# A change to a kernel

A Trainium2 kernel in raw Bass. Each change is traced through the code before it is run; then its result is given, and at the end why.

## The inputs

From the reference program:

~~~python
kernel_name = 'mk_flamingo_gated_d1_seqx_r4_ab3ac4'
~~~

The reference program's inputs, by name, type and shape:

~~~text
x: float32 [4, 512, 512]
ctx_2048: float32 [4, 512, 512]
g_xattn: float32 [1]
g_ffn: float32 [1]
L0_ffn_Wg: float32 [512, 8]
L0_ffn_w1: float32 [8, 512, 2048]
L0_ffn_w2: float32 [8, 2048, 512]
~~~

## The kernel

This version passes the check below. Parts that the changes do not touch are left out, as marked.

~~~python
from contextlib import ExitStack
import concourse.bass as bass
from concourse import mybir
F32 = mybir.dt.float32
F16 = mybir.dt.float16
BF16 = mybir.dt.bfloat16
I32 = mybir.dt.int32
ALU = mybir.AluOpType
ACT = mybir.ActivationFunctionType
X = mybir.AxisListType.X
P = 128
B, T, D = 4, 512, 512
E, F = 8, 2048
S = B * T
C = 640
MT = T // P
NT = S // P
KD = D // P
NF = F // P
NS = C // P
WIDE = 512
FULL = WIDE // P
REST = C - WIDE
PART = 32
PARTS = REST // PART
# ... lines 26 to 33 left out
JC = KD * MT
GROUPS = ((0, 8), (8, 12), (12, 16))
W1_TILES = (0, 1, 3, 7)
NORMS = ((0, 4), (4, 8), (8, 12), (12, 15), (15, 16))
FIRST_KEPT = 6
W_TOP = 32.0
NORM_TOP = 1024.0
W_LEAST = 2.0 ** -100
NORM_LEAST = 2.0 ** -60
# ... lines 43 to 49 stand in the diff
def alone(eng, sem):
    eng.sem_inc(sem, 1)
class Chain:
    def __init__(self, eng, sem, base, steps):
        self.eng, self.sem, self.base, self.steps, self.n = eng, sem, base, steps, 0
    def step(self, ins):
        ins.then_inc(self.sem, 1)
        self.n += 1
        self.eng.wait_ge(self.sem, self.base + self.n)
    def end(self):
        assert self.n == self.steps, (self.n, self.steps)
def build(nc, x, ctx_in, g_xattn, g_ffn, wg, w1, w2, out, xsplit, lists):
    with ExitStack() as stack:
        def sb(name, shape, dt):
            return stack.enter_context(nc.sbuf_tensor(name, shape, dt))
# ... lines 65 to 75 left out
        lists_t = lists.rearrange("(e s p) c -> e p s c", p=P, s=NS)
# ... lines 77 to 80 left out
        w1_split = sb("w1_split", [P, 2, KD, F], F16)
# ... lines 82 to 86 left out
        w2_split = cut(0, 32, F16).rearrange("p (h f d) -> p h f d", h=2, f=NF)
        hidden = cut(32, 32, F16).rearrange("p (h f c) -> p h f c", h=2, f=NF)
        hidden_rest = cut(64, 8, F16).rearrange("p (h f r c) -> p h f r c", h=2, r=PARTS, f=NF)
        rest_rows = cut(64, 8, F16).rearrange("p (h n) -> p h n", h=2)[:, :, 0:NF * PART]
        xT = cut(72, 10, F16).rearrange("p (j c) -> p j c", j=2 * KD)
        x_slots = cut(82, 10, F16).rearrange("p (s c) -> p s c", s=NS)
        acc = cut(92, 10).rearrange("p (s d) -> p s d", s=NS)
# ... lines 94 to 98 left out
        xn_split = cut(80, 8, F16).rearrange("p (m h d) -> p m h d", m=MT, h=2)
        xnT = cut(88, 8).rearrange("p (m k t) -> p m k t", m=MT, k=KD)
        logits, prob, chosen, pos = (
# ... lines 102 to 119 left out
        ident16 = sb("ident16", [P, P], F16)
        before = sb("before", [P, P], F16)
        ones16 = sb("ones16", [P, P], F16)
        ones32 = sb("ones32", [P, P], F32)
        lower_e = sb("lower_e", [P, E, E], F32)
        slot_iota = sb("slot_iota", [P, C], F16)
        wg_sb = sb("wg_sb", [P, KD, E], F32)
# ... lines 127 to 129 left out
        tanhs = sb("tanhs", [P, 2], F32)
# ... lines 131 to 139 left out
        unread = sb("unread", [P, 2, D], BF16)
        shift = sb("shift", [P, NT], F32)
        std_b = sb("std_b", [P, NT], F32)
        std2_b = sb("std2_b", [P, NT], F32)
        rstd_b = sb("rstd_b", [P, NT], F32)
        squares = sb("squares", [P, 2], F32)
        chosen16 = sb("chosen16", [P, NT, E], F16)
        loads = sb("loads", [P, E], I32)
# ... lines 148 to 154 stand in the diff
        unused = sb("unused", [P, 2, NT], F32)
        zeros = sb("zeros", [P, 2 * E * C // P], F32)
        here_gates = sb("here_gates", [P, 2, NT, E], F32)
        entries = sb("entries", [P, NS, 2], F32)
        slot_now = sb("slot_now", [P, NT], F32)
        found = sb("found", [P, NS, 3], F32)
        empty = sb("empty", [P, NS], F32)
# ... lines 162 to 168 stand in the diff
        top1 = sb("top1", [P, NF], F32)
        top2 = sb("top2", [P, KD], F32)
        peak = sb("peak", [P, 2], F32)
        spare = sb("spare", [P, 2], F32)
        peak_all = sb("peak_all", [P, 2], F32)
        unit = sb("unit", [P, 2], F32)
        w_scale = sb("w_scale", [P, 2], F32)
        w_unscale = sb("w_unscale", [P, 2], F32)
        above = cut(40, 4).rearrange("p (i e f) -> p i e f", i=NT, e=E)
        equal = cut(44, 4).rearrange("p (i e f) -> p i e f", i=NT, e=E)
        mm1 = [ps(f"mm1_{i}", [P, 2, 512], F32) for i in range(2)]
        mm2 = [ps(f"mm2_{i}", [P, D], F32) for i in range(2)]
        marks_ps = ps("marks_ps", [P, 512], F32)
        xT_ps = ps("xT_ps", [P, 2 * KD, P], F16)
        def products(f):
            return mm1[0][:, f % 2, :]
        rest1 = mm1[1][:, 0, :].rearrange("p (f c) -> p f c", f=NF)
        rest1_flat = mm1[1][:, 0, :]
        rest_turns = xT_ps[:, :, :].rearrange("p (h j) t -> p h j t", h=2)
        rest2 = mm1[1][:, 1, :]
        rest_idle = mm1[0][:, 0, 0:E]
        turn_xs = [mm1[0][:, i, :].rearrange("p (k t) -> p k t", k=KD) for i in range(2)]
        turn_ns = [mm1[1][:, i, :].rearrange("p (k t) -> p k t", k=KD) for i in range(2)]
        prod = [mm2[0][:, :], mm2[1][:, :]]
        rest_columns = cut(64, 8, F16).rearrange("p (h n) -> p h n", h=2)
        w2_rows = cut(0, 32, F16).rearrange("p (h n) -> p h n", h=2)
# ... lines 195 to 202 left out
        def logits_of(g):
            return late_logit_ps if g == 2 else logit_ps
        def xqT_of(b):
            return xqT[b % 2].rearrange("p (m k t) -> p m k t", m=MT, k=KD)
        xT_banks = [xT_ps, mm2[0][:, :].bitcast(F16).rearrange("p (j t) -> p j t", j=2 * KD)]
        spare_ps = xT_ps[:, :, :].rearrange("p j t -> p (j t)").bitcast(F32)
        logit_ps = spare_ps[:, 0:NT * E].rearrange("p (i e) -> p i e", i=NT)
        tops_ps = spare_ps[0:JC, NT * E:NT * E + P]
        spread_ps = spare_ps[:, NT * E + P:NT * E + P + JC]
        place_ps = mm1[0][:, 0, 0:(NT + 1) * E].rearrange("p (i e) -> p i e", i=NT + 1)
# ... lines 213 to 215 left out
        late_logit_ps = mm1[0][:, 1, 0:NT * E].rearrange("p (i e) -> p i e", i=NT)
        def first_onehot(i):
            if i < FIRST_KEPT:
                return cut(32, 8, F16)[:, i * C:(i + 1) * C]
            return cut(48, 16, F16)[:, (i - FIRST_KEPT) * C:(i - FIRST_KEPT + 1) * C]
        found_ps = marks_ps[:, 0:NS * 3].rearrange("p (s c) -> p s c", s=NS)
        names = """consts_in gains_in w1_in0 w1_in1 w1_in2 w1_in3 w2_in0 w2_in1
        w2_in2 w2_in3 rows_out split_out const_base ident_ready consts tanh_ready prep
# ... lines 224 to 231 stand in the diff
        q = {n: sem(n) for n in names}
        x_in = [sem(f"x_in{b}") for b in range(B)]
        ctx_in_sem = [sem(f"ctx_in{b}") for b in range(B)]
        w1_in = [q[f"w1_in{k}"] for k in range(KD)]
        w2_in = [q[f"w2_in{k}"] for k in range(KD)]
        x_upped = [sem(f"x_upped{b}") for b in range(B)]
        xq_ready = [sem(f"xq_ready{b}") for b in range(B)]
        c_upped = [sem(f"c_upped{b}") for b in range(B)]
        c_ready = [sem(f"c_ready{b}") for b in range(B)]
        split_ready = [sem(f"split_ready{b}") for b in range(B)]
        x_got = [sem(f"x_got{s}") for s in range(NS)]
# ... lines 243 to 249 stand in the diff
        def _(sp):
            for b in range(B):
                sp.dma_start(x_all[:, b * MT:(b + 1) * MT, :], x_t[:, b * MT:(b + 1) * MT, :]).then_inc(x_in[b], 16)
                sp.dma_start(ctx[b].rearrange("p (k n) -> p k n", k=KD), ctx_t[b]).then_inc(ctx_in_sem[b], 16)
            def first_w1():
                for k in range(KD):
                    sp.dma_start(w1_stage[:, k, :], w1_t[0, :, k, :]).then_inc(w1_in[k], 16)
            def first_w2():
# ... lines 258 to 275 left out
            def turn_slots(n):
                sp.wait_ge(q["mm1_done"], n * NF)
                alone(sp, q["sp_passed"])
                for s in range(NS):
# ... lines 280 to 303 left out
            sp.dma_start_transpose(xT[:, :, FULL * P:NS * P], x_slots[:, FULL, :]).then_inc(xT_in[FULL], 16)
# ... lines 305 to 317 left out
        def _(pool):
            for t, v in ((eps4, 4.0 * EPS), (eps_row, 4.0 * D * D * EPS), (unit448, 1.0 / FP8_MAX), (ident32, 0.0), (ones32, 1.0), (ident16, 0.0),
                         (before, 0.0), (ones16, 1.0), (lower_e, 0.0), (spare, 0.0), (zeros, 0.0)):
                last = nc.gpsimd.memset(t[:], v)
            last.then_inc(q["const_base"], 1)
            pool.wait_ge(q["const_base"], 1)
            for t in (ident32, ident16):
                last = nc.gpsimd.affine_select(out=t[:, :], in_=t[:, :], compare_op=ALU.not_equal, fill=1.0, base=0,
                                               pattern=[[-1, P]], channel_multiplier=1)
                if t is ident32:
                    last.then_inc(q["ident_ready"], 1)
# ... lines 329 to 338 left out
            nc.gpsimd.iota(marks[:, :, 0], [[P, NT]], base=1, channel_multiplier=1,
                           allow_small_or_imprecise_dtypes=True).then_inc(q["consts"], 1)
            pool.dma_start(wg_sb[:, :, :], wg_t).then_inc(q["consts_in"], 16)
            pool.dma_start(lists_flat, zeros[:, :]).then_inc(q["zeros_in"], 16)
            def by_blocks(b, scales):
                parts = ctx[b].rearrange("p (j n) -> p j n", n=P)
                return nc.gpsimd.tensor_tensor(parts, parts, scales.unsqueeze(2).broadcast_to([P, JC, P]), ALU.mult)
# ... lines 346 to 351 left out
            def rows_up(b, h):
                pool.wait_ge(q["x_up_ready"], b + 1)
                half = xq[b % 2][:, 2 * h * D:(2 * h + 2) * D].rearrange("p (j n) -> p j n", n=P)
                scales = x_up[:, b, 2 * h * KD:(2 * h + 2) * KD].unsqueeze(2).broadcast_to([P, 2 * KD, P])
                nc.gpsimd.tensor_tensor(half, half, scales, ALU.mult).then_inc(x_upped[b], 1)
            def rows_down(b, ms):
                for m in ms:
                    pool.wait_ge(q["x_rounded"], 2 * b + m // 2 + 1)
                    tile = xq[b % 2][:, m * D:(m + 1) * D].rearrange("p (j n) -> p j n", n=P)
                    scales = x_deq[:, b, m * KD:(m + 1) * KD].unsqueeze(2).broadcast_to([P, KD, P])
                    nc.gpsimd.tensor_tensor(tile, tile, scales, ALU.mult).then_inc(xq_ready[b], 1)
            def low_rows(b, h):
                half = slice(2 * h, 2 * h + 2)
                pool.wait_ge(q["xn_hi"], 2 * b + h + 1)
                nc.gpsimd.tensor_tensor(xn_split[:, half, 1, :], xn[:, half, :], xn_split[:, half, 0, :],
                                        ALU.subtract).then_inc(split_ready[b], 1)
# ... lines 368 to 378 left out
            def weight_peak(j, n):
                pool.wait_ge(q[f"peak{j + 1}_in"], n)
                alone(pool, q["pool_passed"])
                nc.gpsimd.partition_all_reduce(peak_all[:, j:j + 1], peak[:, j:j + 1], P,
                                               bass.bass_isa.ReduceOp.max).then_inc(q[f"peak{j + 1}_out"], 1)
            def gather_x(n, first=False):
                pool.wait_ge(q["idx_ready"], n + 1)
                if not first:
                    for s in range(NS):
                        pool.wait_ge(xT_in[s], 16 * n)
                alone(pool, q["pool_passed"])
                for s in range(NS):
# ... lines 391 to 393 left out
            def gather_acc():
                for s in range(NS):
                    pool.indirect_dma_start(
                        acc[:, s, :], None, out_rows,
                        bass.IndirectOffsetOnAxis(ap=row_next[:, s:s + 1], axis=0)).then_inc(acc_got[s], 16)
            def scatter(e, s):
                pool.wait_ge(q["combined"], e * NS + ORDER.index(s) + 2)
                alone(pool, q["pool_passed"])
                pool.indirect_dma_start(
# ... lines 403 to 409 stand in the diff
            pool.wait_ge(q["zeros_in"], 16)
            pool.wait_ge(q["notes_ready"], 1)
            pool.wait_ge(q["rows_out"], 16 * B)
            gather_acc()
            for i in range(NT):
                for w in range(2):
                    need(pool, q["mm1_done"], min(NF, note_after(2 * i + w)))
                    pool.indirect_dma_start(
# ... lines 418 to 426 stand in the diff
                for s in ORDER[1:]:
                    scatter(e, s)
                for s in range(NS):
                    pool.wait_ge(rows_back[s], 16 * e + 16)
                    alone(pool, q["pool_passed"])
                gather_acc()
            for s in ORDER:
                scatter(E - 1, s)
            for s in range(NS):
                pool.wait_ge(rows_back[s], 16 * E)
        @block.tensor
        def _(pe):
# ... lines 439 to 447 left out
            def turn_x(b, ms=range(MT)):
                for m in ms:
# ... lines 450 to 452 left out
                    for k in range(KD):
                        mm = pe.transpose(turn_xs[m % 2][:, k, :], xq[b % 2][:, (m * KD + k) * P:(m * KD + k + 1) * P],
                                          ident32[:, :])
                    mm.then_inc(q["xT_turned"], 1)
            def attend(b, ms=range(MT)):
                for m in ms:
# ... lines 459 to 462 left out
                    for k in range(KD):
                        mm = pe.matmul(prod[i % len(prod)], xqT_of(b)[:, m, k, :], ctx[b][:, k * T:(k + 1) * T],
                                       start=(k == 0), stop=(k == KD - 1))
                    mm.then_inc(q["prod_done"], 1)
            def turn_norm(b, ms=range(MT)):
                for m in ms:
                    i = b * MT + m
                    pe.wait_ge(q["xn_ready"], i + 1)
                    need(pe, q["xnT_ready"], i - 1)
                    for k in range(KD):
                        mm = pe.transpose(turn_ns[m % 2][:, k, :], xn[:, m, k * P:(k + 1) * P], ident32[:, :])
                    mm.then_inc(q["xnT_turned"], 1)
            def router(b, ms=range(MT)):
                for m in ms:
                    i = b * MT + m
                    g = group_of(i)
                    if g == 2:
                        pe.wait_ge(q["xqT_ready"], NT)
                    else:
                        pe.wait_ge(q["c_kept"], B)
                        need(pe, q["logits_read"], min(g, 2))
                    pe.wait_ge(q["xnT_ready"], i + 1)
                    if i == 0:
                        pe.wait_ge(q["consts_in"], 16)
                    bank = mm1[0][:, 1, :] if g >= 2 else spare_ps
                    for k in range(KD):
                        mm = pe.matmul(bank[:, i * E:(i + COPIES) * E], xnT[:, m, k, :],
                                       wg_sb[:, k, :].unsqueeze(1).broadcast_to([P, COPIES, E]),
                                       start=(k == 0), stop=(k == KD - 1), skip_group_check=True)
                    mm.then_inc(q["logits_done"], 1)
            def gram(j, k):
                pe.wait_ge((w1_in, w2_in)[j][k], 16)
                need(pe, q["sums_read"], j)
                data = (w1_stage[:, k, :], w2_stage[:, WF * k:WF * (k + 1), :].rearrange("p f d -> p (f d)"))[j]
                tops = data.bitcast(BF16).rearrange("p (c t) -> p c t", t=2)[:, :, 1]
                for c in range(NF):
                    piece = tops[:, c * P:(c + 1) * P]
                    mm = pe.matmul(gram_ps, piece, piece, start=(k == 0 and c == 0), stop=(k == KD - 1 and c == NF - 1),
                                   skip_group_check=True)
                mm.then_inc(q["grammed"], 1)
            def sums(j):
                pe.wait_ge(q["squared"], j + 1)
                pe.matmul(sums_ps, ones32[:, :], squares[:, j:j + 1], start=True, stop=True,
                          skip_group_check=True).then_inc(q["summed"], 1)
            def place(g):
                pe.wait_ge(q["chosen_ready"], g + 1)
                if g == 0:
                    pe.wait_ge(q["xqT_ready"], NT)
                else:
                    pe.wait_ge(q["place_read"], g)
                for j in range(*GROUPS[g]):
                    pe.matmul(place_ps[:, j, :], before[:, :], chosen16[:, j, :], start=(j == 0), stop=False,
                              skip_group_check=True)
                    mm = pe.matmul(place_ps[:, j + 1:NT + 1, :], ones16[:, :],
                                   chosen16[:, j:j + 1, :].broadcast_to([P, NT - j, E]), start=False,
                                   stop=(j == NT - 1), skip_group_check=True)
                mm.then_inc(q["placed"], 1)
            def find_rows(i0, i1):
                for i in range(i0, i1):
                    pe.wait_ge(q["onehot_ready"], i + 1)
                    if i == 0:
                        pe.wait_ge(q["sums_read"], 2)
                    for s in range(NS):
# ... lines 526 to 539 stand in the diff
                    pe.wait_ge(xT_in[s - 2], 16)
                for j in range(2 * KD):
                    mm = pe.transpose(into[:, j, :], x_slots[:, s, j * P:(j + 1) * P], ident16[:, :])
                mm.then_inc(q["turned_slots"], 1)
            turn_tops(0)
            spread_tops(0)
            turn_tops(1)
            spread_tops(1)
            gram(0, 0)
# ... lines 549 to 581 left out
            router(0, [0, 1, 2])
            turn_norm(1, [1])
            turn_x(3, [1])
            router(0, [3])
            attend(3, [0])
            turn_norm(1, [2])
            router(1, [0])
            turn_norm(1, [3])
            router(1, [1, 2, 3])
            turn_x(3, [2])
            attend(3, [1, 2])
            turn_norm(2, [0])
            turn_x(3, [3])
# ... lines 595 to 603 stand in the diff
            router(3, [0])
            turn_norm(3, [2])
            router(3, [1])
            place(1)
            turn_norm(3, [3])
            router(3, [2, 3])
# ... lines 610 to 616 stand in the diff
            turn_slots(3, xT_banks[1])
            PASSES = ((0, 0), (0, 1), (1, 0))
            def first_rest(c):
                with nc.tensor.Fori(0, NF) as f:
                    for k in range(KD):
                        for wh, xh in PASSES:
                            pe.matmul(rest1_flat[:, bass.ds(f * PART, PART)], w1_split[:, wh, k, bass.ds(f * P, P)],
                                      xT[:, xh * KD + k, bass.ds(c * PART + WIDE, PART)],
                                      start=(k == 0 and wh + xh == 0), stop=(k == KD - 1 and wh == 1))
            def second_rest(f, first):
                for hh, wh in PASSES:
                    pe.matmul(rest2, rest_columns[:, hh, bass.ds(f * P, P)], w2_rows[:, wh, bass.ds(f * D, D)],
                              start=(first and hh + wh == 0), stop=(hh == 1), skip_group_check=True)
            def first_rows():
                wide = F // PARTS
                for k in range(KD):
                    for wh, xh in PASSES:
                        for g in range(PARTS):
                            mm = pe.matmul(rest1_flat[PART * g:PART * (g + 1), :], xT[:, xh * KD + k, WIDE:WIDE + PART],
                                           w1_split[:, wh, k, wide * g:wide * (g + 1)],
                                           start=(k == 0 and wh + xh == 0), stop=(k == KD - 1 and wh == 1))
                return mm
            def turn_rows():
                for hh in range(2):
                    for j in range(NF // PARTS):
                        mm = pe.transpose(rest_turns[:, hh, j, :], rest_rows[:, hh, P * j:P * (j + 1)], ident16[:, :])
                return mm
            def second(e, s, last, first=0, end=NF, extra=None):
                if first == 0:
                    pe.wait_ge(q["combined"], e * NS + (1 if s < 2 else ORDER.index(s - 2) + 2))
                for f in range(first, end):
# ... lines 648 to 650 left out
                    for hh, wh in PASSES:
                        mm = pe.matmul(mm2[s % 2][:, :], hidden[:, hh, f, s * P:(s + 1) * P], w2_split[:, wh, f, :],
                                       start=(f == 0 and hh + wh == 0), stop=(f == NF - 1 and hh == 1))
                if end == NF:
                    mm.then_inc(q["mm2_done"], 1)
# ... lines 656 to 659 left out
            def no_rest(e, last):
# ... lines 661 to 666 left out
                second(e, 1, last)
            def some_rest(e, last):
                pe.wait_ge(q["rest_lo"], e * PARTS + 1)
                first_rows().then_inc(q["rest_first"], 1)
                second(e, 1, last, 0, NF // 2)
                pe.wait_ge(q["rest_lo"], e * PARTS + 2)
                turn_rows().then_inc(q["rest_turned"], 1)
            def small_rest(e, last):
# ... lines 675 to 677 left out
                second(e, 1, last, NF // 2, NF)
                pe.wait_ge(q["rest_kept"], e + 1)
                for j in range(NF // PARTS):
                    for hh, wh in PASSES:
                        for g in range(PARTS):
                            f = g * (NF // PARTS) + j
                            mm = pe.matmul(rest2[PART * g:PART * (g + 1), :], hidden_rest[:, hh, f, 0, :],
                                           w2_split[:, wh, f, :], start=(j == 0 and hh + wh == 0),
                                           stop=(j == NF // PARTS - 1 and hh == 1))
                mm.then_inc(q["rest2_done"], 1)
            def large_rest(e, last):
                with nc.tensor.Fori(1, PARTS) as c:
                    pe.wait_ge(q["rest_lo"], e * PARTS + c + 1)
                    alone(pe, q["pe_passed"])
                    first_rest(c)
                    end_loop("rest_more")
                second(e, 1, last, NF // 2, NF)
# ... lines 695 to 700 left out
            def expert(e, last):
                for s in range(FULL):
                    pe.wait_ge(xT_in[s], 16 * e + 16)
                for f in range(NF):
                    pe.wait_ge(q["hidden_done"], e * NF + f + 1)
                    for k in range(KD):
                        for wh, xh in PASSES:
# ... lines 708 to 711 left out
                            mm = pe.matmul(products(f), w1_split[:, wh, k, f * P:(f + 1) * P], xT[:, xh * KD + k, 0:WIDE],
                                           start=(k == 0 and wh + xh == 0), stop=(k == KD - 1 and wh == 1))
                    mm.then_inc(q["mm1_done"], 1)
                    if f == 1:
                        load = pe.value_load(loads[0:1, bass.ds(e, 1)], min_val=0, max_val=S)
                second(e, 0, last)
                pe.wait_ge(xT_in[FULL], 16 * e + 16)
                with pe.If(load <= WIDE):
                    no_rest(e, last)
                with pe.Else():
                    some_rest(e, last)
                    with pe.If(load <= WIDE + PART):
                        small_rest(e, last)
                    with pe.Else():
                        large_rest(e, last)
                second(e, 2, last)
                second(e, 3, last)
            pe.wait_ge(q["loads_ready"], 1)
# ... lines 730 to 733 left out
        def _(act):
# ... lines 735 to 748 left out
            def centre(b):
                act.wait_ge(q["var1"], b + 1)
                need(act, q["xT_turned"], (b - 1) * MT)
                for m in range(MT):
                    last = nc.scalar.activation(xq[b % 2][:, m * D:(m + 1) * D], x_tile(b, m), ACT.Identity,
                                                bias=mv[:, b % 2, m, 0:1], scale=-1.0)
                last.then_inc(q["centred"], 1)
            def by_parts(b, ms, scales):
                for j in range(ms[0] * KD, (ms[-1] + 1) * KD):
                    last = nc.scalar.activation(xq[b % 2][:, j * P:(j + 1) * P], xq[b % 2][:, j * P:(j + 1) * P], ACT.Copy,
                                                scale=scales[:, b, j:j + 1])
                return last
# ... lines 761 to 768 left out
            def context_by_blocks(b, scales):
                for j in range(JC):
                    block = ctx[b][:, j * P:(j + 1) * P]
                    last = nc.scalar.activation(block, block, ACT.Copy, scale=scales[:, b, j:j + 1])
                return last
# ... lines 774 to 792 left out
            def gain():
                act.wait_ge(q["gains_in"], 32)
                nc.scalar.activation(tanhs[:, 0:1], gains[:, 0:1], ACT.Tanh, scale=-1.0)
                nc.scalar.activation(tanhs[:, 1:2], gains[:, 1:2], ACT.Tanh).then_inc(q["tanh_ready"], 1)
# ... lines 797 to 806 left out
            def normalise(b, ms):
                for m in ms:
# ... lines 809 to 812 left out
                    need(act, q["xnT_turned"], (b - 1) * MT + m + 1)
                    nc.scalar.activation(xn[:, m, :], x_tile(b, m), ACT.Identity, bias=shift[:, i:i + 1],
                                         scale=rstd_b[:, i:i + 1]).then_inc(q["xn_ready"], 1)
            def copy_norm(b, ms):
                for m in ms:
                    need(act, q["logits_done"], (b - 1) * MT + m + 1)
                    act.wait_ge(q["xnT_turned"], b * MT + m + 1)
                    nc.scalar.activation(xnT[:, m, :, :], turn_ns[m % 2], ACT.Copy).then_inc(q["xnT_ready"], 1)
# ... lines 821 to 825 left out
            def keep_logits(g):
                tiles = slice(*GROUPS[g])
                act.wait_ge(q["logits_done"], GROUPS[g][1])
                nc.scalar.activation(logits[:, tiles, :], logits_of(g)[:, tiles, :], ACT.Copy).then_inc(q["logits_read"], 1)
            def exponents():
                act.wait_ge(q["exp_in"], 1)
                nc.scalar.activation(prob[:, :, :], prob[:, :, :], ACT.Exp).then_inc(q["exp_out"], 1)
# ... lines 833 to 836 left out
            act.dma_start(gains[:, 0:1], g_xattn.unsqueeze(0).broadcast_to([P, 1])).then_inc(q["gains_in"], 16)
            act.dma_start(gains[:, 1:2], g_ffn.unsqueeze(0).broadcast_to([P, 1])).then_inc(q["gains_in"], 16)
# ... lines 839 to 950 left out
            def expert(e, last):
# ... lines 952 to 973 left out
                if not last:
                    for s in range(KD):
                        split_w1(e + 1, s)
            with nc.scalar.Fori(0, E - 1) as e:
                expert(e, False)
            expert(E - 1, True)
        @block.vector
        def _(dve):
# ... lines 982 to 988 stand in the diff
                return x_all[:, b * MT + m, :]
            def over(ap, n):
                return ap.unsqueeze(len(ap.shape)).broadcast_to(list(ap.shape) + [n])
            def blocks(ap):
                return ap.rearrange("p (j d) -> p j d", d=P)
            def inverse_root(var, twice_root, work, result):
                prep.step(V.reciprocal(work, twice_root))
                prep.step(V.scalar_tensor_tensor(work, var, EPS, work, ALU.add, ALU.mult))
                prep.step(V.scalar_tensor_tensor(work, twice_root, 0.25, work, ALU.mult, ALU.add))
                prep.step(V.reciprocal(result, work))
            prep = Chain(dve, q["prep"], 0, None)
            def row_stats(b):
                dve.wait_ge(x_in[b], 16)
                need(dve, q["var1"], b)
                for m in range(MT):
                    last = V.bn_stats(bn[:, m, :], x_tile(b, m))
                prep.step(last)
                need(dve, q["centred"], b - 1)
                for m in range(MT):
                    last = V.bn_aggr(mv[:, b % 2, m, :], bn[:, m, :])
                last.then_inc(q["var1"], 1)
# ... lines 1010 to 1030 left out
            def context_most(b):
# ... lines 1032 to 1035 left out
                V.tensor_tensor(c_most_diag, ident32[0:JC, 0:JC], c_most[:, 0:1].broadcast_to([JC, JC]),
# ... lines 1037 to 1053 left out
            def snap_to(data, mag):
                prep.step(V.scalar_tensor_tensor(data, mag, SNAP_MIN, data, ALU.max, ALU.add))
            def snap_back(data, mag):
                return V.scalar_tensor_tensor(data, mag, SNAP_MIN, data, ALU.max, ALU.subtract)
# ... lines 1058 to 1066 left out
            def residual(b, ms=range(MT)):
                for m in ms:
# ... lines 1069 to 1071 left out
                    V.scalar_tensor_tensor(x_tile(b, m), prod[(b * MT + m) % len(prod)], tanhs[:, 0:1], x_tile(b, m),
                                           ALU.mult, ALU.add,
# ... lines 1074 to 1078 left out
            def norm_scale(g):
# ... lines 1080 to 1083 left out
                prep.step(V.scalar_tensor_tensor(std2_b[:, tiles], row_square[:, tiles], D * EPS, std2_b[:, tiles], ALU.add,
                                                 ALU.mult))
                prep.step(V.scalar_tensor_tensor(std2_b[:, tiles], std_b[:, tiles], 0.25 / D, std2_b[:, tiles], ALU.mult,
                                                 ALU.add))
                prep.step(V.reciprocal(rstd_b[:, tiles], std2_b[:, tiles]))
                V.tensor_tensor(shift[:, tiles], neg_mean[:, tiles], rstd_b[:, tiles], ALU.mult).then_inc(q["norm_scale"], 1)
            def low_rows(b, h):
                half = slice(2 * h, 2 * h + 2)
                dve.wait_ge(q["xn_hi"], 2 * b + h + 1)
                V.tensor_tensor(xn_split[:, half, 1, :], xn[:, half, :], xn_split[:, half, 0, :],
                                ALU.subtract).then_inc(split_ready[b], 1)
# ... lines 1095 to 1098 left out
            def first_scale(j):
# ... lines 1100 to 1104 left out
                prep.step(V.tensor_scalar(u.bitcast(I32), u.bitcast(I32), float(HALF_BIAS), None, ALU.add))
                prep.step(V.tensor_scalar(u.bitcast(I32), u.bitcast(I32), EXPONENT, None, ALU.bitwise_and))
                V.tensor_scalar(w_unscale[:, j:j + 1], u, 1.0 / NORM_TOP, None, ALU.mult)
# ... lines 1108 to 1114 left out
            def w_scales(n, j, steps):
                ch = Chain(dve, q["scaling"], steps, SCALE_STEPS)
                dve.wait_ge(q[f"peak{j + 1}_out"], n)
                u = unit[:, j:j + 1]
                ch.step(V.tensor_scalar(u, peak_all[:, j:j + 1], W_LEAST, None, ALU.max))
                ch.step(V.tensor_scalar(u.bitcast(I32), u.bitcast(I32), EXPONENT, None, ALU.bitwise_and))
                V.tensor_scalar(w_unscale[:, j:j + 1], u, 1.0 / W_TOP, None, ALU.mult)
                ch.step(V.reciprocal(w_scale[:, j:j + 1], u))
                V.tensor_scalar(w_scale[:, j:j + 1], w_scale[:, j:j + 1], W_TOP, None,
                                ALU.mult).then_inc(q[f"scale{j + 1}_ready"], 1)
                ch.end()
# ... lines 1126 to 1130 left out
            def peak_w2(n, k):
                dve.wait_ge(w2_in[k], 16 * n + 16)
                return V.tensor_reduce(top2[:, k:k + 1], w2_stage[:, WF * k:WF * (k + 1), :].rearrange(
                    "p f d -> p (f d)"), X, ALU.max, apply_absolute_value=True)
            def low_w1(n, k):
# ... lines 1136 to 1140 left out
                V.scalar_tensor_tensor(w1_split[:, 1, k, :], w1_stage[:, k, :], w_scale[:, 0:1], w1_split[:, 0, k, :],
                                       ALU.mult, ALU.subtract).then_inc(q["w1_lo"], 1)
            def choose(g):
                i0, i1 = GROUPS[g]
                n, tiles = i1 - i0, slice(i0, i1)
                dve.wait_ge(q["logits_read"], g + 1)
# ... lines 1147 to 1150 left out
                mine, other = over(logit, E), logit.unsqueeze(2).broadcast_to([P, n, E, E])
                lower = lower_e[:, :, :].unsqueeze(1).broadcast_to([P, n, E, E])
                prep.step(V.tensor_tensor(above[:, tiles], other, mine, ALU.subtract))
                prep.step(V.scalar_tensor_tensor(equal[:, tiles], above[:, tiles], 0.0, lower, ALU.is_equal, ALU.mult))
                prep.step(V.scalar_tensor_tensor(above[:, tiles], above[:, tiles], 0.0, equal[:, tiles], ALU.is_gt, ALU.add))
                prep.step(V.tensor_reduce(chosen[:, tiles, :], above[:, tiles], X, ALU.add))
                V.tensor_scalar(chosen16[:, tiles, :], chosen[:, tiles, :], 2.0, None,
                                ALU.is_lt).then_inc(q["chosen_ready"], 1)
                prep.step(V.tensor_scalar(chosen[:, tiles, :], chosen[:, tiles, :], 2.0, None, ALU.is_lt))
            def first_places(g):
                tiles = slice(*GROUPS[g])
                dve.wait_ge(q["placed"], g + 1)
                prep.step(V.scalar_tensor_tensor(slot_now[:, tiles], place_ps[:, tiles, 0], float(C), chosen[:, tiles, 0],
                                                 ALU.is_lt, ALU.mult))
                V.scalar_tensor_tensor(slot_now[:, tiles], place_ps[:, tiles, 0], 1.0, slot_now[:, tiles], ALU.add,
                                       ALU.mult).then_inc(q["place_read"], 1)
                dve.wait_ge(q["place_read"], g + 1)
            def first_onehots(i0, i1):
                for i in range(i0, i1):
# ... lines 1170 to 1174 left out
                    V.tensor_scalar(first_onehot(i), slot_iota[:, :], slot_now[:, i:i + 1], None,
                                    ALU.is_equal).then_inc(q["onehot_ready"], 1)
            def first_rows():
                dve.wait_ge(q["found_done"], NT)
                V.tensor_scalar(row_next[:, :], found_ps[:, :, 0], -1.0, 0.0, ALU.add, ALU.max).then_inc(q["idx_ready"], 1)
                prep.step(V.tensor_scalar(empty[:, :], found_ps[:, :, 0], 0.0, SKIP, ALU.is_equal, ALU.mult))
                V.scalar_tensor_tensor(back_next[:, :], found_ps[:, :, 0], -1.0, empty[:, :], ALU.add,
                                       ALU.add).then_inc(q["rows_found"], 1)
            def places():
                dve.wait_ge(q["place_read"], len(GROUPS))
                prep.step(V.scalar_tensor_tensor(chosen[:, :, :], place_ps[:, 0:NT, :], float(C), chosen[:, :, :],
                                                 ALU.is_lt, ALU.mult))
                prep.step(V.scalar_tensor_tensor(codes[:, :, :], place_ps[:, 0:NT, :], 1.0,
                                                 first_code[:, :].unsqueeze(1).broadcast_to([P, NT, E]), ALU.add, ALU.add))
                prep.step(V.tensor_tensor(codes[:, :, :], codes[:, :, :], chosen[:, :, :], ALU.mult))
            def powers():
                prep.step(V.tensor_reduce(row_a[:, :], logits[:, :, :], X, ALU.max))
                V.tensor_tensor(prob[:, :, :], logits[:, :, :], over(row_a[:, :], E), ALU.subtract).then_inc(q["exp_in"], 1)
            def gates():
                dve.wait_ge(q["exp_out"], 1)
                prep.step(V.tensor_reduce(row_a[:, :], prob[:, :, :], X, ALU.add))
                prep.step(V.reciprocal(row_a[:, :], row_a[:, :]))
# ... lines 1197 to 1204 stand in the diff
                prep.step(V.tensor_tensor(code_of[:, 1, :], code_of[:, 1, :], code_of[:, 0, :], ALU.subtract))
                for w in range(2):
                    here = here_gates[:, w, :, :]
                    prep.step(V.tensor_tensor(here, codes[:, :, :], over(code_of[:, w, :], E), ALU.is_equal))
                    prep.step(V.tensor_tensor(here, here, prob[:, :, :], ALU.mult))
                    V.tensor_reduce(notes[:, w, :, 1], here, X, ALU.add)
# ... lines 1211 to 1235 stand in the diff
            row_root(0)
            context_most(0)
            row_max(0)
            context_scales(0)
            row_scales(0)
            row_stats(1)
            context_top(1)
            row_stats(2)
# ... lines 1244 to 1314 left out
            choose(1)
            low_rows(3, 0)
            first_onehots(6, 7)
            first_places(1)
            first_onehots(7, 12)
            low_rows(3, 1)
            choose(2)
            powers()
# ... lines 1323 to 1333 stand in the diff
                    dve.wait_ge(q["hidden_hi"], e * NF + f + 1)
                    V.scalar_tensor_tensor(hidden[:, 1, f, 0:WIDE], products(f), 0.0, hidden[:, 0, f, 0:WIDE],
                                           ALU.max, ALU.subtract).then_inc(q["hidden_done"], 1)
                    dve.wait_ge(q["w2_hi"], e * NF + f + 1)
                    V.scalar_tensor_tensor(w2_split[:, 1, f, :], w2_stage[:, f, :], w_scale[:, 1:2],
                                           w2_split[:, 0, f, :], ALU.mult, ALU.subtract).then_inc(q["w2_lo"], 1)
                    if not last:
                        ins = peak_w1(n, f)
# ... lines 1342 to 1345 left out
                def combine(s):
                    dve.wait_ge(q["mm2_done"], e * FULL + s + 1)
                    V.scalar_tensor_tensor(acc[:, s, :], mm2[s % 2][:, :], gate_now[:, s:s + 1], acc[:, s, :],
                                           ALU.mult, ALU.add).then_inc(q["combined"], 1)
                def low_rest(c):
                    dve.wait_ge(q["rest_hi"], e * PARTS + c + 1)
                    V.scalar_tensor_tensor(rest_piece(1, c), rest1, 0.0, rest_piece(0, c),
                                           ALU.max, ALU.subtract).then_inc(q["rest_lo"], 1)
                def combine_rest():
                    dve.wait_ge(q["rest2_done"], e + 1)
                    ch = Chain(dve, q["rest_sum"], e * PARTS, PARTS)
                    ch.step(V.scalar_tensor_tensor(acc[:, FULL, :], rest2, gate_rest[:, 1:2], acc[:, FULL, :],
                                                   ALU.mult, ALU.add))
                    for g in range(PARTS):
                        ins = V.scalar_tensor_tensor(acc[0:PART, FULL, :], rest2[PART * g:PART * (g + 1), :],
                                                     gate_rest[0:PART, 0:1], acc[0:PART, FULL, :], ALU.mult, ALU.add)
                        if g < PARTS - 1:
                            ch.step(ins)
                        else:
                            ins.then_inc(q["combined"], 1)
                    ch.end()
                    dve.wait_ge(q["combined"], e * NS + ORDER.index(FULL) + 2)
# ... lines 1368 to 1384 stand in the diff
                    read_list(n)
                for c in range(1, PARTS):
                    low_rest(c)
                if not last:
                    peak_w2(n, 2)
                    peak_w2(n, 3).then_inc(q["peaked"], 1)
                    dve.wait_ge(q["peaked"], e * 2 + 2)
                    w_peak(n, 1)
                combine(1)
                combine_rest()
                if not last:
# ... lines 1396 to 1398 left out
                if not last:
                    w_scales(n, 1, e * 2 * SCALE_STEPS + SCALE_STEPS)
# ... lines 1401 to 1407 left out
def kernel(**inputs):
# ... lines 1409 to 1418 left out
    args.append(nc.dram_tensor("x_split", (S, 2 * D), F16, kind="Internal").ap())
# ... lines 1420 to 1422 left out
~~~

## The check

Each version is built for the chip and then run in the instruction-level simulator with its race detector on. The run must end, and the outputs must be finite and agree with the reference within bounds. A version can fail by a data race, a semaphore race, a deadlock, NaN or inf, wrong values, a read of memory that it has not written, or a refusal by the build. The simulator fills memory that was never written with NaN and refuses most reads of bytes that still belong to an earlier tile.

## Change 1, to the kernel above

~~~diff
--- before.py
+++ after.py
@@ -43,7 +43,7 @@
 GATE_SCALE = 2.0 ** 14
 SKIP = 4096.0
 FREE_NOTES = 4
-COPIES = 8
+COPIES = 16
 def need(eng, sem, value):
     if not isinstance(value, int) or value > 0:
         eng.wait_ge(sem, value)
@@ -148,7 +148,7 @@
         row_a = sb("row_a", [P, NT], F32)
         codes = sb("codes", [P, NT, E], F32)
         first_code = sb("first_code", [P, E], F32)
-        marks = sb("marks", [P, NT, 3], F16)
+        marks = sb("marks", [P, NT, 1], F16)
         notes = sb("notes", [P, 2, NT, 2], F32)
         goals = sb("goals", [P, 2, NT], I32)
         code_of = sb("code_of", [P, 2, NT], F32)
@@ -162,7 +162,7 @@
         row_next = sb("row_next", [P, NS], I32)
         back_next = sb("back_next", [P, NS], I32)
         back_now = sb("back_now", [P, NS], I32)
-        gate_next = sb("gate_next", [P, NS], F32)
+        unscale_now = sb("unscale_now", [P, 2], F32)
         gate_now = sb("gate_now", [P, NS], F32)
         gate_rest = sb("gate_rest", [P, 2], F32)
         is_small = sb("is_small", [P, E], F32)
@@ -224,8 +224,8 @@
         var1 std1_ready centred x_up_ready x_mag_ready x_rounded xT_turned xqT_ready
         ctop ctop_turned ctop_diag ctop_all c_kept c_up_ready c_mag_ready c_rounded
         grammed squared summed sums_read prod_done prod_read mean2 row_squared std2_ready norm_scale xn_ready xn_hi
-        xnT_turned xnT_ready logits_done logits_read exp_in exp_out chosen_ready rows_found gates_found placed place_read loads_ready first_list listed
-        notes_ready zeros_in lists_out entries_in pool_passed dve_passed pe_passed onehot_ready found_done found_read idx_ready
+        xnT_turned xnT_ready logits_done logits_read exp_in exp_out chosen_ready rows_found placed place_read loads_ready listed
+        notes_ready zeros_in lists_out entries_in pool_passed dve_passed pe_passed onehot_ready found_done idx_ready
         peak1_in peak1_out peak2_in peak2_out scale1_ready scale2_ready scaling
         peaked now_ready w1_hi w1_lo w2_hi w2_lo mm1_done hidden_hi hidden_done mm2_done combined
         turned_slots sp_passed rest_first rest_turned rest_kept rest_more rest_hi rest_lo rest2_done rest2_read rest_sum""".split()
@@ -243,7 +243,7 @@
         acc_got = [sem(f"acc_got{s}") for s in range(NS)]
         xT_in = [sem(f"xT_in{s}") for s in range(NS)]
         rows_back = [sem(f"rows_back{s}") for s in range(NS)]
-        FIND_STEPS, SCALE_STEPS = 2, 3
+        FIND_STEPS, SCALE_STEPS, NOW_STEPS = 1, 3, 5
         WF = NF // KD
         block = stack.enter_context(nc.Block())
         @block.sync
@@ -403,7 +403,7 @@
                     out_rows, bass.IndirectOffsetOnAxis(ap=back_now[:, s:s + 1], axis=0), acc[:, s, :], None,
                     bounds_check=S - 1, oob_is_err=False).then_inc(rows_back[s], 16)
             def note_after(j):
-                return (j - FREE_NOTES) * 2 // 3 + 1
+                return (j - FREE_NOTES) * 4 // 7 + 1
             nc.gpsimd.partition_all_reduce(spare[:, 0:1], spare[:, 1:2], P, bass.bass_isa.ReduceOp.max)
             pool.wait_ge(q["split_out"], 32 * B)
             gather_x(0, first=True)
@@ -418,9 +418,11 @@
                         lists, bass.IndirectOffsetOnAxis(ap=goals[:, w, i:i + 1], axis=0), notes[:, w, i, :], None,
                         bounds_check=E * C - 1, oob_is_err=False).then_inc(q["lists_out"], 16)
             pool.wait_ge(q["lists_out"], 16 * 2 * NT)
+            pool.dma_start(entries[:, :, :], lists_t[0]).then_inc(q["entries_in"], 16)
             with nc.gpsimd.Fori(0, E - 1) as e:
+                weight_peak(0, e + 1)
+                pool.wait_ge(q["now_ready"], e * NOW_STEPS + 1)
                 pool.dma_start(entries[:, :, :], lists_t[e + 1]).then_inc(q["entries_in"], 16)
-                weight_peak(0, e + 1)
                 gather_x(e + 1)
                 scatter(e, ORDER[0])
                 weight_peak(1, e + 1)
@@ -526,14 +528,6 @@
                         mm = pe.matmul(found_ps[:, s, 0:1], first_onehot(i)[:, s * P:(s + 1) * P], marks[:, i, 0:1],
                                        start=(i == 0 and s == 0), stop=(i == NT - 1), skip_group_check=True)
                     mm.then_inc(q["found_done"], 1)
-            def find_gates():
-                pe.wait_ge(q["first_list"], 1)
-                pe.wait_ge(q["rows_found"], 1)
-                for i in range(NT):
-                    for s in range(NS):
-                        mm = pe.matmul(found_ps[:, s, 1:3], first_onehot(i)[:, s * P:(s + 1) * P], marks[:, i, 1:3],
-                                       start=False, stop=(i == NT - 1), skip_group_check=True)
-                mm.then_inc(q["gates_found"], 1)
             def turn_slots(s, into):
                 pe.wait_ge(x_got[s], 16)
                 if s >= 2:
@@ -595,9 +589,10 @@
             turn_norm(2, [1, 2])
             attend(3, [3])
             turn_norm(2, [3])
+            router(2, [0, 1])
             place(0)
             sums(1)
-            router(2, [0, 1, 2])
+            router(2, [2])
             turn_norm(3, [0])
             router(2, [3])
             turn_norm(3, [1])
@@ -610,7 +605,6 @@
             find_rows(0, 7)
             place(2)
             find_rows(7, 16)
-            find_gates()
             turn_slots(0, xT_banks[0])
             turn_slots(1, xT_banks[1])
             turn_slots(2, xT_banks[0])
@@ -982,7 +976,6 @@
             V = nc.vector
             dve.sem_inc(q["hidden_done"], 2)
             dve.sem_inc(q["combined"], 1)
-            dve.sem_inc(q["found_read"], 1)
             dve.sem_inc(q["rest_lo"], 1)
             dve.sem_inc(q["rest2_read"], 1)
             def x_tile(b, m):
@@ -1197,8 +1190,6 @@
                 prep.step(V.tensor_tensor(prob[:, :, :], prob[:, :, :], over(row_a[:, :], E), ALU.mult))
                 prep.step(V.scalar_tensor_tensor(prob[:, :, :], prob[:, :, :], GATE_SCALE, chosen[:, :, :], ALU.mult,
                                                  ALU.mult))
-                prep.step(V.tensor_copy(marks[:, :, 1], prob[:, :, 0]))
-                V.tensor_tensor(marks[:, :, 2], prob[:, :, 0], marks[:, :, 1], ALU.subtract).then_inc(q["first_list"], 1)
             def notes_of_rows():
                 prep.step(V.tensor_reduce(code_of[:, 0, :], codes[:, :, :], X, ALU.max))
                 prep.step(V.tensor_reduce(code_of[:, 1, :], codes[:, :, :], X, ALU.add))
@@ -1211,25 +1202,16 @@
                 prep.step(V.tensor_scalar(unused[:, :, :], code_of[:, :, :], 0.0, 2 * SKIP, ALU.is_equal, ALU.mult))
                 V.scalar_tensor_tensor(goals[:, :, :], code_of[:, :, :], -1.0, unused[:, :, :], ALU.add,
                                        ALU.add).then_inc(q["notes_ready"], 1)
-            def first_gates():
-                dve.wait_ge(q["gates_found"], 1)
-                V.tensor_copy(found[:, :, 1:3], found_ps[:, :, 1:3]).then_inc(q["found_read"], 1)
-                dve.wait_ge(q["found_read"], 2)
-                prep.step(V.tensor_tensor(gate_next[:, :], found[:, :, 1], found[:, :, 2], ALU.add))
-                prep.step(V.tensor_scalar(gate_next[:, :], gate_next[:, :], tanhs[:, 1:2], None, ALU.mult))
-                prep.step(V.tensor_scalar(gate_next[:, :], gate_next[:, :], 1.0 / GATE_SCALE, None, ALU.mult))
             def list_loads():
                 V.tensor_scalar(is_small[:, :], place_ps[:, NT, :], float(WIDE + PART), None, ALU.is_le)
                 V.tensor_copy(loads[:, :], place_ps[:, NT, :]).then_inc(q["loads_ready"], 1)
             def read_list(n):
                 ch = Chain(dve, q["listed"], (n - 1) * FIND_STEPS, FIND_STEPS)
-                dve.wait_ge(q["entries_in"], 16 * n)
+                dve.wait_ge(q["entries_in"], 16 * n + 16)
                 V.tensor_scalar(empty[:, :], entries[:, :, 0], 0.0, SKIP, ALU.is_equal, ALU.mult)
                 ch.step(V.tensor_scalar(row_next[:, :], entries[:, :, 0], -1.0, 0.0, ALU.add, ALU.max))
-                V.scalar_tensor_tensor(back_next[:, :], entries[:, :, 0], -1.0, empty[:, :], ALU.add, ALU.add)
-                ch.step(V.tensor_scalar(gate_next[:, :], entries[:, :, 1], tanhs[:, 1:2], None, ALU.mult))
-                V.tensor_scalar(gate_next[:, :], gate_next[:, :], 1.0 / GATE_SCALE, None,
-                                ALU.mult).then_inc(q["idx_ready"], 1)
+                V.scalar_tensor_tensor(back_next[:, :], entries[:, :, 0], -1.0, empty[:, :], ALU.add,
+                                       ALU.add).then_inc(q["idx_ready"], 1)
                 ch.end()
             row_stats(0)
             context_top(0)
@@ -1323,11 +1305,10 @@
             first_places(2)
             first_onehots(12, 16)
             first_rows()
+            places()
             list_loads()
-            places()
             gates()
             notes_of_rows()
-            first_gates()
             def expert(e, last):
                 n = e + 1
                 for f in range(NF):
@@ -1368,17 +1349,21 @@
                     alone(dve, q["rest2_read"])
                 for s in range(NS):
                     dve.wait_ge(acc_got[s], 16 * e + 16)
-                ch = Chain(dve, q["now_ready"], e * 3, 3)
+                V.tensor_copy(unscale_now[:, :], w_unscale[:, :])
+                if not last:
+                    w_scales(n, 0, e * 2 * SCALE_STEPS)
+                    peak_w2(n, 0)
+                    peak_w2(n, 1)
+                dve.wait_ge(q["entries_in"], 16 * e + 16)
+                ch = Chain(dve, q["now_ready"], e * NOW_STEPS, NOW_STEPS)
                 V.tensor_copy(back_now[:, :], back_next[:, :])
-                ch.step(V.tensor_scalar(gate_now[:, :], gate_next[:, :], w_unscale[:, 0:1], w_unscale[:, 1:2],
+                ch.step(V.tensor_scalar(gate_now[:, :], entries[:, :, 1], tanhs[:, 1:2], None, ALU.mult))
+                ch.step(V.tensor_scalar(gate_now[:, :], gate_now[:, :], 1.0 / GATE_SCALE, None, ALU.mult))
+                ch.step(V.tensor_scalar(gate_now[:, :], gate_now[:, :], unscale_now[:, 0:1], unscale_now[:, 1:2],
                                         ALU.mult, ALU.mult))
                 ch.step(V.tensor_tensor(gate_rest[:, 0:1], gate_now[:, FULL:NS], is_small[:, bass.ds(e, 1)], ALU.mult))
                 ch.step(V.tensor_tensor(gate_rest[:, 1:2], gate_now[:, FULL:NS], gate_rest[:, 0:1], ALU.subtract))
                 ch.end()
-                if not last:
-                    w_scales(n, 0, e * 2 * SCALE_STEPS)
-                    peak_w2(n, 0)
-                    peak_w2(n, 1)
                 combine(0)
                 low_rest(0)
                 if not last:
~~~

### Trace

**Step 1, the hunks.**
- `COPIES` 8 to 16: the width of the router's matmuls, in `spare_ps` or `mm1[0][:, 1, :]`.
- `marks` shrinks to one column. `gate_next` goes and `unscale_now` [P, 2] comes.
- Names `first_list`, `gates_found` and `found_read` go.
- `FIND_STEPS` becomes 1, and `NOW_STEPS` = 5 is new.
- `note_after` slope goes from 2/3 to 4/7.
- Pool: list 0 is loaded before the loop. In the loop `weight_peak(0)` comes first, then a wait on `now_ready`, then the load of list e+1.
- PE: `find_gates` goes, and two tiles of `router(2)` move ahead of `place(0)`.
- DVE: the `found_read` seed, the `marks` gates and `first_gates` go. `read_list` waits 16 later. `places` precedes `list_loads`. The now chain is rebuilt after `w_scales`.

**Step 2, the wider router.** Columns are `i*E:(i+COPIES)*E`. Tile 0 writes 0:128, tile 8 writes 64:192, tile 11 writes 88:216, all in `spare_ps`. Tiles 12 and 15 write 96:224 and 120:248 in the other bank. All lie within 512 fp32. Does this hit live data? A tile writes only its own columns and later ones, so finished logits keep their data. `tops_ps` (128:256) is overlapped, but `pe.wait_ge(q["c_kept"], B)` precedes groups 0 and 1. `spread_ps` starts at 256 and is not reached. Group 1 against the read of group 0 is held by `need(pe, q["logits_read"], min(g, 2))`. Each tile starts with k == 0, so bits cleared in the bank matter only inside a four-matmul chain, and no other group runs inside one.

**Step 3, `router(2, [0, 1])` before `place(0)`.** Could PE now wait for something that needs `place(0)`? Tiles 8 and 9 need `logits_read` 1 and `xnT_ready` 9 and 10. The preceding `turn_norm(2, [3])` has i = 11 and `need(pe, q["xnT_ready"], i - 1)`, so 10 was already reached. `place(0)` itself needs `chosen_ready` 1, and `choose(0)` needs `logits_read` 1. Both waits were already due before `place(0)` could run. Increments of `logits_done` stay in tile order. No cycle is added.

**Step 4, `find_gates` gone: what its waits ordered.** `first_list` came after `places` had read `place_ps`, which is bank `mm1[0][:, 0, :]`. That bank is `products(0)`, written by PE in expert 0. Does anything still hold PE back? `pe.wait_ge(q["loads_ready"], 1)` stands before the expert loop. `loads_ready` rises on the copy in `list_loads`, now after `places()`, whose reads are prep steps that are waited for. The `is_small` read precedes that copy on the same engine, whose queue the Trainium skill's PSUM page calls strict FIFO. The swap restores the order exactly.

The other bank of `mm1[0]` held late logits. `keep_logits(2)` is followed by `choose(2)`, `chosen_ready` 3 and `place(2)` on PE. `rows_found` guarded only the second write of `found_ps`, which is gone. `turn_slots(0)` writes `xT_ps`, whose logits were read before `chosen_ready` 2. One-hots are read only by `find_rows`, earlier on PE than the products that let `hidden` be written.

**Step 5, `marks`.** `iota` writes `marks[:, :, 0]`, and `find_rows` reads `marks[:, i, 0:1]`. Columns 1 and 2 have no printed user left. `found` is left unused, and that is harmless.

**Step 6, is list 0 complete and in the right order?** `codes` is computed for all E experts, and `goals` is code minus 1, so expert 0's notes are scattered with the others. `slot_now` is (place + 1) times chosen, and the code is place + 1 + `first_code`. The value of `first_code` is left out; the list's `(e s p)` layout fits e*C. Then row and gate for a slot share s and p with `found_ps`. The gate is prob * `GATE_SCALE`, later times `tanhs[:, 1:2]` and 1/`GATE_SCALE`, as lists 1 to 7 already had. The load follows `pool.wait_ge(q["lists_out"], 16 * 2 * NT)`, so the DRAM writes have landed.

**Step 7, counts on `entries_in`.** List n arrives at 16n + 16. Expert 0 waits 16, then `read_list(1)` waits 32. Expert 3 waits 64, then 80. Expert 7 waits 128, and 1 + 7 loads give 128. Can two loads be in flight? Load e+1 waits for `now_ready` 5e + 1, which follows DVE's wait for 16e + 16. Only one is ever open, so the Trainium skill's DMA warning about a shared semaphore does not apply.

Overwrite of `entries`: the last read of list e is the first `ch.step` into `gate_now`, and that is the increment counted. The reads of `read_list(e)` lie earlier on DVE. The chain has five steps: three on `gate_now`, two on `gate_rest`. `read_list` has one step, with base n-1.

**Step 8, deadlock around the loop top.** DVE of expert e waits `acc_got`, then in `w_scales` `peak1_out` e+1. Pool gives that in `weight_peak(0)`, now before its `now_ready` wait. `peak1_in` was needed by `w_scales` before too; its producer's lines are left out. DVE then passes `peak_w2`, list e and step 1; Pool loads list e+1; `read_list` raises `idx_ready` to e+2 and `gather_x(e+1)` goes. `peak_w2(n, 0)` and `(n, 1)` already stood ahead of `read_list`, so gathers depended on them before. If the order on Pool were reversed there would be a cycle; as written there is none.

**Step 9, `unscale_now`.** The copy reads both columns before `w_scales(n, 0)` overwrites column 0. `w_scales(n, 1)` of the previous expert wrote column 1 and was followed by a waited step. On the last expert no `w_scales` runs; the copy is followed by two waited `gate_now` steps before the read, so the value is not stale. Two pointer scalars share F32. `back_now` is still written after `acc_got`, hence after the old scatters.

**Step 10, the rest.** `note_after(31)` = 108 // 7 + 1 = 16, equal to NF; `note_after(3)` = 0 is skipped; `note_after(4)` = 1. All are reachable in expert 0's first product, which needs no list. One open point: other register-valued Pool waits are followed by `alone`, and the new `now_ready` wait goes straight to `dma_start`. The Trainium skill does not say that this is refused, and no printed line does. Left-out users of `now_ready` with the old stride cannot be checked.

**Step 11, weighing.** No fault was found in the printed lines. The riskiest new access is Pool's overwrite of `entries` while DVE takes gates from it, closed by `pool.wait_ge(q["now_ready"], e * NOW_STEPS + 1)`; next is `products(0)` over `place_ps`, closed by `places()` before `list_loads()`. The forecast is a pass, with the unseen lines and the bare wait as remaining risk.

Verdict before the run: it passes the check (chance of passing: 79 in 100).

### Result

The version passed the check. It also gave the right result on a Trainium2 chip.

## Why change 1 passed

A near version failed with a data race:

~~~text
PsumBankConflict: PSUM bank conflict (core 0): PE WRITE(mm1_0) and the earlier DVE READ(mm1_0) both use PSUM bank 0, partitions 0-31, and nothing orders them: the earlier instruction is DVE instruction #235 and engine PE is only synchronized with DVE instructions through #233.
[cut]
~~~

From that version to this one:

~~~diff
--- before.py
+++ after.py
@@ -44,4 +44,5 @@
 SKIP = 4096.0
 FREE_NOTES = 4
+COPIES = 16
 def need(eng, sem, value):
     if not isinstance(value, int) or value > 0:
@@ -162,4 +163,5 @@
         back_next = sb("back_next", [P, NS], I32)
         back_now = sb("back_now", [P, NS], I32)
+        unscale_now = sb("unscale_now", [P, 2], F32)
         gate_now = sb("gate_now", [P, NS], F32)
         gate_rest = sb("gate_rest", [P, 2], F32)
@@ -485,7 +487,9 @@
                     if i == 0:
                         pe.wait_ge(q["consts_in"], 16)
+                    bank = mm1[0][:, 1, :] if g >= 2 else spare_ps
                     for k in range(KD):
-                        mm = pe.matmul(logits_of(g)[:, i, :], xnT[:, m, k, :], wg_sb[:, k, :],
-                                       start=(k == 0), stop=(k == KD - 1))
+                        mm = pe.matmul(bank[:, i * E:(i + COPIES) * E], xnT[:, m, k, :],
+                                       wg_sb[:, k, :].unsqueeze(1).broadcast_to([P, COPIES, E]),
+                                       start=(k == 0), stop=(k == KD - 1), skip_group_check=True)
                     mm.then_inc(q["logits_done"], 1)
             def gram(j, k):
@@ -586,7 +590,8 @@
             attend(3, [3])
             turn_norm(2, [3])
+            router(2, [0, 1])
             place(0)
             sums(1)
-            router(2, [0, 1, 2])
+            router(2, [2])
             turn_norm(3, [0])
             router(2, [3])
@@ -1301,6 +1306,6 @@
             first_onehots(12, 16)
             first_rows()
+            places()
             list_loads()
-            places()
             gates()
             notes_of_rows()
@@ -1345,4 +1350,5 @@
                 for s in range(NS):
                     dve.wait_ge(acc_got[s], 16 * e + 16)
+                V.tensor_copy(unscale_now[:, :], w_unscale[:, :])
                 if not last:
                     w_scales(n, 0, e * 2 * SCALE_STEPS)
@@ -1354,5 +1360,5 @@
                 ch.step(V.tensor_scalar(gate_now[:, :], entries[:, :, 1], tanhs[:, 1:2], None, ALU.mult))
                 ch.step(V.tensor_scalar(gate_now[:, :], gate_now[:, :], 1.0 / GATE_SCALE, None, ALU.mult))
-                ch.step(V.tensor_scalar(gate_now[:, :], gate_now[:, :], w_unscale[:, 0:1], w_unscale[:, 1:2],
+                ch.step(V.tensor_scalar(gate_now[:, :], gate_now[:, :], unscale_now[:, 0:1], unscale_now[:, 1:2],
                                         ALU.mult, ALU.mult))
                 ch.step(V.tensor_tensor(gate_rest[:, 0:1], gate_now[:, FULL:NS], is_small[:, bass.ds(e, 1)], ALU.mult))
~~~

The easiest place to break was the bank `mm1[0][:, 0, :]`. It holds `place_ps`, which `places()` reads on the Vector engine, and it is also `products(0)`, which PE writes in expert 0. The removed `find_gates` had made PE wait on `first_list`, raised only after `places()`. With that wait gone, PE is held by `pe.wait_ge(q["loads_ready"], 1)`. That is enough only if the increment follows every read of `place_ps`, and `places()` before `list_loads()` ensures it.

The near version called `list_loads()` first, so `loads_ready` rose before the two reads in `places()`. Its message names a PE write of `mm1_0`, bank 0, against DVE read #235, with PE synchronized only through #233. Likely #233 is the `loads` copy, #235 the `codes` read, and the PE write the first product. The rule is in the message and the PSUM page: two engines on one bank and the same partitions need an order. The other hunks do not change that order.

The trace in hindsight. The forecast was right, for the real cause. Step 4 decided it: it matched `place_ps` with `products(0)`, saw what `first_list` had ordered, and closed the gap with `loads_ready` and the swap. Recounted: 88:216 for tile 11, 120:248 for tile 15, 1 + 7 loads giving 128, and `note_after(31)` = 108 // 7 + 1 = 16.

Step 6 left `first_code` open, step 8 the producer of `peak1_in`, and step 10 the left-out users of `now_ready` and the wait without `alone`. The pass shows that none of these breaks the version in the simulator or, in the stated run, on the chip.

To carry over. When a removed block carried an engine's wait, list the PSUM reads that wait had ordered, and check that the remaining semaphore is raised only after the last of them, before the bank is reused.
